# A change to a kernel

A Trainium2 kernel in raw Bass for eight cores. Each change is traced through the code before it is run; then its result is given, and at the end why.

## The inputs

From the reference program:

~~~python
kernel_name = 'mk_prb_d1_jaxref_1024_cd3849'
def setup_inputs(seed: int = 0):
    np.random.seed(seed)
    _w = jnp.asarray
    def _L0_attn_setup():
        import jax, jax.numpy as jnp
        import numpy as np
        D_MODEL = 1024
        D_STATE = 128
        BATCH = 16
        SEQ = 2048
        LN_EPS = 1e-05
        key = jax.random.key(seed)
        ks = jax.random.split(key, 4)
        x = jax.random.normal(ks[0], (BATCH, SEQ, D_MODEL), dtype=jnp.float32)
        A = jax.random.normal(ks[1], (D_STATE, D_STATE), dtype=jnp.float32) * 0.01
        B = jax.random.normal(ks[2], (D_STATE, D_MODEL), dtype=jnp.float32) * 0.01
        C = jax.random.normal(ks[3], (D_MODEL, D_STATE), dtype=jnp.float32) * 0.01
        D = jnp.ones((D_MODEL,), dtype=jnp.float32)
        gamma = jnp.ones((D_MODEL,), dtype=jnp.float32)
        beta = jnp.zeros((D_MODEL,), dtype=jnp.float32)
        return {'x': x, 'A': A, 'B': B, 'C': C, 'D': D, 'gamma': gamma, 'beta': beta}
    _L0_attn_in = _L0_attn_setup()
    def _L0_ffn_setup():
        import jax, jax.numpy as jnp
        import numpy as np
        D_IN, D_HID = (1024, 4096)
        def _ternary(key, shape):
            return jax.random.randint(key, shape, -1, 2).astype(jnp.float32)
        def _tlin(x, w, s):
            return jnp.einsum('bsi,oi->bso', x, w) * s
        key = jax.random.key(seed)
        ks = jax.random.split(key, 12)
        inv = lambda fan: 1.0 / np.sqrt(fan).astype(np.float32)
        return {'x': jax.random.normal(ks[0], (4, 2048, D_IN), dtype=jnp.float32), 'w1_w': _ternary(ks[1], (D_HID, D_IN)), 'w1_s': jax.random.uniform(ks[2], (D_HID,), dtype=jnp.float32) * inv(D_IN), 'w2_w': _ternary(ks[3], (D_HID, D_IN)), 'w2_s': jax.random.uniform(ks[4], (D_HID,), dtype=jnp.float32) * inv(D_IN), 'h1_w': _ternary(ks[5], (D_HID, D_HID)), 'h1_s': jax.random.uniform(ks[6], (D_HID,), dtype=jnp.float32) * inv(D_HID), 'h2_w': _ternary(ks[7], (D_HID, D_HID)), 'h2_s': jax.random.uniform(ks[8], (D_HID,), dtype=jnp.float32) * inv(D_HID), 'w3_w': _ternary(ks[9], (D_IN, D_HID)), 'w3_s': jax.random.uniform(ks[10], (D_IN,), dtype=jnp.float32) * inv(D_HID)}
    _L0_ffn_in = _L0_ffn_setup()
    _d = {
        "L0_attn_x": _L0_attn_in["x"],
        "L0_attn_A": _L0_attn_in["A"],
        "L0_attn_B": _L0_attn_in["B"],
        "L0_attn_C": _L0_attn_in["C"],
        "L0_attn_D": _L0_attn_in["D"],
        "L0_attn_gamma": _L0_attn_in["gamma"],
        "L0_attn_beta": _L0_attn_in["beta"],
        "L0_ffn_w1_w": _L0_ffn_in["w1_w"],
        "L0_ffn_w1_s": _L0_ffn_in["w1_s"],
        "L0_ffn_w2_w": _L0_ffn_in["w2_w"],
        "L0_ffn_w2_s": _L0_ffn_in["w2_s"],
        "L0_ffn_h1_w": _L0_ffn_in["h1_w"],
        "L0_ffn_h1_s": _L0_ffn_in["h1_s"],
        "L0_ffn_h2_w": _L0_ffn_in["h2_w"],
        "L0_ffn_h2_s": _L0_ffn_in["h2_s"],
        "L0_ffn_w3_w": _L0_ffn_in["w3_w"],
        "L0_ffn_w3_s": _L0_ffn_in["w3_s"],
    }
    _x0 = _d["L0_attn_x"]
    _d["L0_attn_x"] = jax.random.normal(jax.random.fold_in(jax.random.key(seed), 1), (16, 2048, 1024), dtype=_x0.dtype)
    del _x0
    return _d
~~~

## The kernel

This version passes the check below. Parts that the changes do not touch are left out, as marked.

~~~python
import numpy as np
import ml_dtypes
import concourse.bass as bass
import concourse.mybir as mybir
from concourse.bass_utils import run_bass_kernel_spmd
F32 = mybir.dt.float32
BF16 = mybir.dt.bfloat16
F16 = mybir.dt.float16
AF = mybir.ActivationFunctionType
OP = mybir.AluOpType
SEQ = 2048
DM = 1024
EPS = 1e-5
NT = 4
T = 1024
HALF = 512
NB = 8
NG = 16
# ... lines 19 to 23 left out
KB = 1024
# ... lines 25 to 30 left out
IN_X = {"B11": (0, 7), "T3": (1, 8), "B21": (2, 9), "B22": (3, 10), "T2": (4, 0), "T1": (5, 4), "T4": (6, 2)}
OUT_C = {"C11": (7, 1), "C12": (8, 3), "C21": (9, 5), "C22": (10, 6)}
TSUM = (("T3", 0, 4), ("T3", 4, 4), ("T3", 8, 4), ("T3", 12, 3),
        ("T2", 0, 4), ("T2", 4, 4), ("T2", 8, 4), ("T1", 0, 4), ("T1", 4, 4),
# ... lines 35 to 41 stand in the diff
W3_FRESH = ("P1", "P6", "P5")
W3_SUM = ("S3", "S2", "S1", "S4")
LEFT = ("P6", "P7", "P4", "P3")
def _build():
# ... lines 46 to 51 left out
    at_d = din("at", [128, 128])
    bt_d = din("bt", [128, DM])
# ... lines 54 to 56 left out
    h1_d = din("h1t", [64, 128, 2048])
# ... lines 58 to 63 left out
    h1_b = dtmp("h1b", [64, 128, 2048], F16)
# ... lines 65 to 67 left out
    r_d = dtmp("rpart", [32, 128, DM], F32)
    at = [1152]
    def place(name, cols, dt, off=None):
        size = cols * (4 if dt == F32 else 2)
        if off is None:
            off = at[0]
            at[0] += (size + 31) // 32 * 32
        return nc.alloc_sbuf_tensor_at(name, [128, cols], dt, offset=off)
# ... lines 76 to 79 left out
    def slot_at(i, off=0):
        return SL + 16 * KB * i + off
    slot_h = [place(f"slh{i}", 8192, F16, slot_at(i)) for i in range(11)]
# ... lines 83 to 86 left out
    cells = (cell_h, cell_b)
# ... lines 88 to 90 left out
    atb = place("atb", 128, BF16)
    eyeb = place("eyeb", 128, F16)
# ... lines 93 to 106 left out
    xnt = place("xnt", 8 * T, F16, slot_at(8))
    xsum = {n: place(f"x{n}", 4 * HALF, F16, slot_at(10, 4 * KB * i)) for i, n in enumerate(("T3", "T2", "T1", "T4"))}
    rb = [place(f"rb{i}", DM, F32, slot_at(7, 4 * KB * i)) for i in range(4)]
    xs = [place(f"xs{i}", DM, F32, slot_at(0 if i < 4 else 7, 4 * KB * (i % 4))) for i in range(8)]
    xnb = [place(f"xnb{i}", DM, F16, slot_at(2, 2 * KB * i)) for i in range(2)]
    btb = place("btb", DM, F16, slot_at(2, 4 * KB))
    tmp = [place(f"tmp{i}", HALF, F32, slot_at(4, 2 * KB * i)) for i in range(4)]
    w3s = place("w3sb", DM, F32, slot_at(4, 8 * KB))
    xs4 = [place(f"xt{i}", DM, F32, slot_at(4, 4 * KB * i)) for i in range(4)]
    w3t = place("w3sc", DM, F32, slot_at(2, 6 * KB))
    s1w = [place(f"s1w{i}", HALF, F32, slot_at(2, 10 * KB + 2 * KB * i)) for i in range(3)] + [s1]
    u2w = [place(f"u2w{i}", HALF, F32, slot_at(5, 2 * KB * i)) for i in range(4)]
    u3w = [place(f"u3w{i}", HALF, F32, slot_at(5, 8 * KB + 2 * KB * i)) for i in range(4)]
# ... lines 120 to 125 stand in the diff
    tb = [place(f"tb{i}", DM, F32, slot_at(3, 8 * KB + 4 * KB * i)) for i in range(2)]
    gbc = place("gbc", DM, F32, slot_at(5, 8 * KB))
    bbc = place("bbc", DM, F32, slot_at(5, 12 * KB))
    d1b = place("d1b", DM, F32, slot_at(6, 8 * KB))
    ctb = place("ctb", DM, BF16, slot_at(6, 12 * KB))
    ps = [nc.alloc_psum_tensor(f"ps{i}", [128, HALF], F32) for i in range(4)]
# ... lines 132 to 137 stand in the diff
    c1, c2, c3, w3c = S("c1"), S("c2"), S("c3"), S("w3c")
    at_in = S("at_in")
    w_st1 = [S(f"w_st1_{i}") for i in range(8)]
    rows_in, ct_in, bt_in, w3s_in = S("rows_in"), S("ct_in"), S("bt_in"), S("w3s_in")
    gb_in = S("gb_in")
    x_in = [S(f"x_in{i}") for i in range(NB)]
# ... lines 144 to 146 left out
    w_st = [S(f"w_st{i}") for i in range(8)]
    r_st = [S(f"r_st{i}") for i in range(2)]
    r_in = [S(f"r_in{i}") for i in range(4)]
    o_st = [S(f"o_st{i}") for i in range(4)]
    mm_1, mm_p, mm_w = (S(n) for n in ("mm_1", "mm_p", "mm_w"))
    mm_t, mm_xb, mm_cs, mm_sc = (S(n) for n in ("mm_t", "mm_xb", "mm_cs", "mm_sc"))
    a_c1, a_gate, a_s1, a_out, a_scan = (S(n) for n in ("a_c1", "a_gate", "a_s1", "a_out", "a_scan"))
    v_con, v_norm, v_br, v_scan, v_fin = (S(n) for n in ("v_con", "v_norm", "v_br", "v_scan", "v_fin"))
    v_l1, v_w1, v_xsum = S("v_l1"), S("v_w1"), S("v_xsum")
    v_wsum, v_tsum, v_acc, v_row = S("v_wsum"), S("v_tsum"), S("v_acc"), S("v_row")
# ... lines 157 to 162 stand in the diff
        return 7 * G + PROD.index(name) + 1
    def n_ws(G, name):
        return 4 * G + ("S3", "S2", "S1", "S4").index(name) + 1
    def n_acc(G, name):
        return 5 * G + ("U2", "U3", "C22", "C21", "C12").index(name) + 1
# ... lines 168 to 176 left out
    def n_gate(t, p, name):
        return 4 * (t * NG + p) + ("C11", "C22", "C21", "C12").index(name) + 1
    def n_g1(t, p, name):
        return 3 * (t * NG + p) + ("H22", "H21", "H12").index(name) + 1
# ... lines 181 to 205 stand in the diff
        return (t * NB + c) * 8 + op
    def n_fin(q, f, i, op):
# ... lines 208 to 237 left out
        return ord_of(t)[4 * (p % 2):4 * (p % 2) + 4]
    def cell_of(t, name, g):
# ... lines 240 to 245 stand in the diff
        return sum(sum(ord_of(i)[j % 8] == c for j in range(w3_units(i))) +
                   (l1_loads(i, c) + h_loads(i, c) if i else 0) for i in range(t))
    def n_cell_l1(t, p, i):
# ... lines 249 to 255 stand in the diff
    def loaded(t, c, n):
        return (w_in if t else w_cast)[c], 16 * n
    def unit_h(name, g):
        return {"a": 2 * g, "e": 2 * g + 1, "b": 2 * (NG + g), "c": 2 * (NG + g) + 1}[name]
# ... lines 260 to 275 left out
    def xb_after(t, k):
        part = norm_part(t, k)
# ... lines 278 to 290 left out
    def load_l1(e, t, p, i):
        c = l1_set(t, p)[i]
        l1_cell_free(e, t, p, i)
        if t == 0:
            dst, src = ((slice(0, DM), slice(0, DM)), (slice(0, 2 * DM), slice(DM, 3 * DM)),
                        (slice(DM, 2 * DM), slice(3 * DM, 4 * DM)))[i]
            e.dma_start(cell_h[c][:, dst], w12_d[p][:, src]).then_inc(w_cast[c], 16)
        else:
            cols = slice(DM if t == 1 and i == 2 else 0, 2 * DM if i < 3 else DM)
            e.dma_start(cell_h[c][:, cols], w12_b[p, i][:, cols]).then_inc(w_in[c], 16)
# ... lines 301 to 311 left out
    def load_h(e, t, lay, g, name):
        G, c = group(t, lay, g), cell_of(t, name, g)
        if lay == 0 and g < 2 and (name != "e" or g == 0):
            n = ord_of(t).index(c)
            e.wait_ge(mm_1, n_1(t, 14 + n // 4, LEFT[n % 4], 1))
            if t < 2:
                e.wait_ge(v_w1, n_w1(t, 14 + n // 4, "S4"))
            if t == 0 and n % 4 < 3:
                e.wait_ge(w_st[c], 16 * 8)
            if t == 1 and n % 4 >= 2:
                e.wait_ge(w_st1[c], 16 * 8)
        elif name == "e":
            e.wait_ge(mm_p, n_p(G - 1, "P2"))
            e.wait_ge(v_wsum, n_ws(G - 1, "S4"))
        else:
            e.wait_ge(mm_p, n_p(G - 2, {"a": "P5", "b": "P7", "c": "P4"}[name]))
        if t == 0 and (lay > 0 or g > 1 or (name == "e" and g > 0)):
            e.wait_ge(w_st[c], 16 * (n_cell_h(0, lay, g, name) - 1))
# ... lines 330 to 335 stand in the diff
    def load_w3(e, t, j):
        c = ord_of(t)[j % 8]
# ... lines 338 to 344 left out
            e.wait_ge(mm_p, n_p(G, {"a": "P5", "b": "P7", "c": "P4", "e": "P2", "d": "P3"}[name]))
        if t == 0 and j == 0:
# ... lines 347 to 353 stand in the diff
            name, kc = W3_PROD[j // 4], j % 4
            src = {"P1": w3_b[kc], "P2": w3_b[4 + kc], "P4": w3_b[12 + kc], "P7": w3_s[0, kc],
                   "P6": w3_s[1, kc], "P5": w3_s[2, kc], "P3": w3_s[3, kc]}[name]
        e.dma_start(cell_b[c][:], src).then_inc(w_in[c], 16)
    def next_h(t, lay, g, ahead):
        n = lay * NG + g + ahead
        return divmod(n, NG) if n < 2 * NG else None
    def sync_program(e):
        def x_load(t, c):
            e.dma_start(xbuf(t, c)[:], x_rows(t, c)).then_inc(x_in[c], 16)
        def branch_load(t, c):
            if c >= 2:
                e.wait_ge(v_br, n_br(t, c - 2, 8))
            e.dma_start(xr[c % 2][:], x_rows(t, c)).then_inc(br_in[c % 2], 16)
# ... lines 368 to 370 left out
        def last_layer_0():
# ... lines 372 to 375 left out
            for q in range(2):
# ... lines 377 to 382 left out
                for f in range(2):
                    for g in range(8):
# ... lines 385 to 393 left out
                        for k in range(2):
                            part = norm_part(0, 2 * j + k)
# ... lines 396 to 398 left out
        def last_layer(t):
# ... lines 400 to 406 left out
            for n, name in enumerate(W3_PROD):
                for k in range(8 * n, 8 * n + 8):
                    part = norm_part(t, k)
# ... lines 410 to 435 left out
        for t in range(NT):
# ... lines 437 to 454 left out
            for lay in range(2):
                for g in range(NG):
# ... lines 457 to 492 left out
                    if t == 1 and lay == 0 and g in (0, 2, 4, 6):
                        if g == 0:
                            e.wait_ge(mm_1, n_1(t, 15, "P3", 1))
                            e.wait_ge(g_l1, n_g1(t, 15, "H12"))
                            for i in range(4):
# ... lines 498 to 508 stand in the diff
                last_layer(t)
        for i in range(4):
            e.wait_ge(o_st[i], 16 * 2 * NT)
    def tensor_program(e):
        def transposes(t, c):
            cc = t * NB + c
            e.wait_ge(*normed_by(t, c))
            if cc == 0:
# ... lines 517 to 526 stand in the diff
            e.wait_ge(*turned_by(t, 4 * f + 3))
            if t == 0 and f == 1:
                e.wait_ge(v_norm, n_xb(0, 0))
            e.wait_ge(bt_in, 16 * (t + 1))
            if t > 0:
                e.wait_ge(v_br, n_br(t - 1, 7, 5))
# ... lines 533 to 538 left out
        def scan(t, n):
            if n == 0:
                e.wait_ge(v_scan, t * 65 + 1)
                e.wait_ge(v_l1, n_v1(t, 15, "C12g"))
                e.wait_ge(at_in, 16)
# ... lines 544 to 547 left out
        def branch(t, c):
            if c == 0:
                e.wait_ge(a_scan, t * 64 + 64)
                e.wait_ge(ct_in, 16 * (t + 1))
                e.wait_ge(v_norm, n_xb(t, 1))
            else:
                e.wait_ge(v_br, n_br(t, c - 1, 3))
            for f in range(2):
                e.matmul(pC[f][:], states[:, HIST + c * 128:HIST + (c + 1) * 128],
                         ctb[:, f * HALF:(f + 1) * HALF], start=True, stop=True).then_inc(mm_cs, 1)
        def product(bank, w, x, first, tail=None):
# ... lines 559 to 566 left out
        def norm_tick(t, k):
            part = norm_part(t, k)
# ... lines 569 to 633 left out
        for t in range(NT):
            for p in range(NG):
# ... lines 636 to 644 left out
                e.wait_ge(*loaded(t, l1_set(t, p)[0], n_cell_l1(t, p, 0)))
# ... lines 646 to 648 left out
                    e.wait_ge(v_l1, n_v1(t, p - 1, "H11"))
                else:
# ... lines 651 to 657 stand in the diff
                    if t > 0:
                        e.wait_ge(v_fin, n_bank_w3(t - 1, 1))
                product1(1, 0, ca, 0, "00", "P1", True)
                if t == 0:
                    e.wait_ge(v_w1, n_w1(t, p, "S2"))
# ... lines 663 to 669 stand in the diff
                if p > 0:
                    e.wait_ge(v_l1, n_v1(t, p - 1, "C21g"))
                product1(1, 1, ca, DM, "T2", "P6", True)
                e.wait_ge(*loaded(t, l1_set(t, p)[1], n_cell_l1(t, p, 1)))
# ... lines 674 to 680 left out
                product1(1, 1, cb, DM, "T3", "P7", False)
                e.wait_ge(*loaded(t, l1_set(t, p)[2], n_cell_l1(t, p, 2)))
                if t < 2:
                    e.wait_ge(v_w1, n_w1(t, p, "S1"))
                if p > 0:
# ... lines 686 to 691 stand in the diff
                product1(1, 2, cc, 0, "T1", "P5", True)
                e.wait_ge(v_l1, n_v1(t, p, "U3"))
                product1(0, 1, cc, DM, "T4", "P4", False)
                e.wait_ge(v_l1, n_v1(t, p, "U3g"))
                product1(1, 1, cc, DM, "T4", "P4", False)
                if t < 2:
                    e.wait_ge(v_w1, n_w1(t, p, "S4"))
                else:
                    e.wait_ge(*loaded(t, l1_set(t, p)[3], n_cell_l1(t, p, 3)))
# ... lines 701 to 705 left out
                    xb(0, p)
            for lay in range(2):
# ... lines 708 to 714 stand in the diff
                            scan(t, scan_step(g, i))
                        if lay == 1 and i == (1 if g else 3) and g < NB:
                            branch(t, g)
                    begin = g == 0
                    e.wait_ge(*loaded(t, cell_of(t, "a", g), n_cell_h(t, lay, g, "a")))
# ... lines 720 to 727 left out
                    if begin and lay == 0:
                        e.wait_ge(v_tsum, n_ts1(t, 14, "T2"))
                    else:
                        e.wait_ge(a_out, n_out(G - 1, "C21"))
                        if begin:
                            e.wait_ge(v_tsum, n_ts2(t, 0, "T2", 14))
# ... lines 734 to 736 left out
                    e.wait_ge(*loaded(t, cell_of(t, "e", g), n_cell_h(t, lay, g, "e")))
# ... lines 738 to 740 left out
                    product(bank_x, A12, X["B21"], False)
                    side(2)
                    e.wait_ge(v_acc, n_acc(G, "U2"))
                    product(bank_y, A21, X["T3"], False)
                    side(3)
# ... lines 746 to 752 stand in the diff
                            e.wait_ge(v_tsum, n_ts2(t, 0, "T1", 15))
                    product(bank_z, A11, X["T1"], True)
# ... lines 755 to 761 stand in the diff
                    e.wait_ge(v_acc, n_acc(G, "C22"))
                    product(bank_z, S24, X["B22"], False)
# ... lines 764 to 768 left out
    def vector_program(e):
        def stats(t, c):
            x, n, cc = xbuf(t, c), bnx[c % 2], t * NB + c
            e.wait_ge(x_in[c], 16 * (t + 1))
            e.bn_stats(n[:, 0:6], x[:, 0:HALF]).then_inc(v_norm, 1)
            e.bn_stats(n[:, 6:12], x[:, HALF:DM]).then_inc(v_norm, 1)
            e.wait_ge(v_norm, n_norm(t, c, 2))
            e.bn_aggr(mv[:, 2 * cc:2 * cc + 2], n[:]).then_inc(v_norm, 1)
        def normed(t, c):
            cc = t * NB + c
# ... lines 779 to 781 left out
            e.tensor_scalar(xnb[c % 2][:], xbuf(t, c)[:], mv[:, 2 * cc:2 * cc + 1], rstd[:, cc:cc + 1],
                            op0=OP.subtract, op1=OP.mult).then_inc(v_norm, 1)
# ... lines 784 to 790 stand in the diff
            if f == 0:
                if t > 0:
                    e.wait_ge(v_scan, t * 65)
                if t % 2 == 0:
                    e.memset(xbb[:, 0:HIST], 0.0).then_inc(v_norm, 1)
                else:
                    e.tensor_copy(xbb[:, 0:HIST], xbb[:, T:T + HIST]).then_inc(v_norm, 1)
# ... lines 798 to 803 stand in the diff
            X = {a: xsum[a][:].rearrange("p (k n) -> p k n", k=4)[:, :, lo] for a in xsum}
            e.wait_ge(*turned_by(t, c))
            e.tensor_tensor(X["T3"], xn[:, 4:8, hi], xn[:, 0:4, hi], op=OP.subtract).then_inc(v_xsum, 1)
            e.wait_ge(v_xsum, n_xsum(t, c, "T3"))
            e.tensor_tensor(X["T2"], X["T3"], xn[:, 0:4, lo], op=OP.add).then_inc(v_xsum, 1)
            e.wait_ge(v_xsum, n_xsum(t, c, "T2"))
            e.tensor_tensor(X["T1"], xn[:, 4:8, hi], X["T2"], op=OP.subtract).then_inc(v_xsum, 1)
            e.tensor_tensor(X["T4"], xn[:, 4:8, lo], X["T2"], op=OP.subtract).then_inc(v_xsum, 1)
        def scan(t, n):
            if n == 0:
                e.wait_ge(v_norm, n_xb(t, 1))
            e.wait_ge(mm_sc, t * 64 + n + 1)
            e.tensor_tensor(sct[:], pS[:, 0:NCHK], scan_view(xbb, HIST - NBURN + n),
                            op=OP.add).then_inc(v_scan, 1)
        def branch(t, c, part):
            cc, s = t * NB + c, c % 2
            x, y, bn = xr[s], tb[s], bny[s]
            if part == 1:
                if c == 0:
                    e.wait_ge(rows_in, 16 * (t + 1))
                    e.tensor_scalar(d1b[:], d1b[:], 1.0, None, op0=OP.add).then_inc(v_row, 1)
                    e.wait_ge(v_row, t + 1)
                e.wait_ge(br_in[s], 16 * (t * 4 + c // 2 + 1))
                if c >= 2:
                    e.wait_ge(r_st[s], 16 * (t * 4 + c // 2))
                e.scalar_tensor_tensor(y[:], x[:], mv[:, 2 * cc:2 * cc + 1], d1b[:],
                                       op0=OP.subtract, op1=OP.mult).then_inc(v_br, 1)
                e.wait_ge(v_br, n_br(t, c, 1))
                for f in range(2):
                    h = slice(f * HALF, (f + 1) * HALF)
                    e.wait_ge(mm_cs, 2 * cc + 1 + f)
                    e.scalar_tensor_tensor(y[:, h], y[:, h], rstd[:, cc:cc + 1], pC[f][:],
                                           op0=OP.mult, op1=OP.add).then_inc(v_br, 1)
            if part == 2:
                e.wait_ge(v_br, n_br(t, c, 3))
                e.bn_stats(bn[:, 0:6], y[:, 0:HALF]).then_inc(v_br, 1)
                e.bn_stats(bn[:, 6:12], y[:, HALF:DM]).then_inc(v_br, 1)
                e.wait_ge(v_br, n_br(t, c, 5))
                e.bn_aggr(mvy[:, 2 * c:2 * c + 2], bn[:]).then_inc(v_br, 1)
            if part == 3:
                e.wait_ge(v_br, n_br(t, c, 6))
                if c == 0:
                    e.wait_ge(gb_in, 32 * (t + 1))
                e.scalar_tensor_tensor(y[:], y[:], mvy[:, 2 * c:2 * c + 1], gbc[:],
                                       op0=OP.subtract, op1=OP.mult).then_inc(v_br, 1)
                e.wait_ge(v_br, n_br(t, c, 7))
                e.wait_ge(g_br, 3 * cc + 3)
                e.scalar_tensor_tensor(y[:], y[:], rsy[:, c:c + 1], x[:],
                                       op0=OP.mult, op1=OP.add).then_inc(v_br, 1)
# ... lines 853 to 860 left out
        def tsum_op(dst, x, y, op, sem):
            e.tensor_tensor(dst, x, y, op=op).then_inc(sem, 1)
        def tsum2(t, lay, lo, hi):
            X = {k: slot_b[v[1]] for k, v in IN_X.items()} if lay == 0 else {k: slot_b[v] for k, v in W3_T.items()}
# ... lines 865 to 892 left out
        def l1_wsum(t, p, part):
            k = l1_set(t, p)
            ca, cb, cc, cd = (cell_h[c] for c in k)
            lo, hi = slice(0, DM), slice(DM, 2 * DM)
            e.wait_ge(*loaded(t, k[0], n_cell_l1(t, p, 0)))
            e.wait_ge(*loaded(t, k[1], n_cell_l1(t, p, 1)))
            e.wait_ge(*loaded(t, k[2], n_cell_l1(t, p, 2)))
            if t == 0 and part == 0:
                e.tensor_tensor(cb[:, hi], ca[:, lo], cb[:, hi], op=OP.subtract).then_inc(v_w1, 1)
                e.wait_ge(v_w1, n_w1(t, p, "S3"))
                e.tensor_tensor(ca[:, hi], cc[:, hi], cb[:, hi], op=OP.subtract).then_inc(v_w1, 1)
# ... lines 904 to 907 left out
            e.tensor_tensor(cc[:, lo], ca[:, hi], ca[:, lo], op=OP.add).then_inc(v_w1, 1)
# ... lines 909 to 914 left out
            e.tensor_tensor(cd[:, lo], cb[:, lo], ca[:, hi], op=OP.subtract).then_inc(v_w1, 1)
        def tsum1(t, k):
            c = slice(k * HALF, (k + 1) * HALF)
            X = {a: slot_h[v[0]] for a, v in IN_X.items()}
            e.wait_ge(g_l1, n_g1(t, k, "H12"))
            e.wait_ge(v_l1, n_v1(t, k, "H11"))
# ... lines 921 to 926 stand in the diff
        def norm_tick(t, k):
            part = norm_part(t, k)
            if part is not None:
                (stats, normed, turned)[part[1]](t + 1, part[0])
            if xb_after(t, k - 2) is not None:
                keep_xb(t + 1, xb_after(t, k - 2))
        def last_layer_0():
            for q in range(2):
                for f in range(2):
                    for g in range(8):
                        for i in range(4):
                            if g == 7:
# ... lines 939 to 944 left out
                                e.tensor_tensor(tmp[i][:], ps[W3BANK[i]][:], w3s[:, h], op=OP.mult).then_inc(v_fin, 1)
                                e.wait_ge(v_fin, n_fin(q, f, i, 1))
                                e.wait_ge(r_in[i], 16 * (q + 1))
                                e.tensor_tensor(rb[i][:, h], rb[i][:, h], tmp[i][:], op=OP.add).then_inc(v_fin, 1)
                            if i % 2 == 1:
                                norm_tick(0, ((q * 2 + f) * 8 + g) * 2 + i // 2)
        def last_layer(t):
            lo, hi = slice(0, HALF), slice(HALF, DM)
            for n, name in enumerate(W3_PROD):
                for i in range(4):
# ... lines 955 to 960 left out
                    if name in ("P6", "P7"):
                        dst = (u2w if name == "P6" else u3w)[i]
                        e.tensor_tensor(dst[:], bank[:], s1w[i][:], op=OP.add).then_inc(v_fin, 1)
# ... lines 964 to 967 left out
                    if name == "P2":
# ... lines 969 to 971 left out
                        e.tensor_tensor(y[:], bank[:], w3t[:, lo], op=OP.mult).then_inc(v_fin, 1)
                        continue
                    add = {"P4": s1w, "P5": u3w, "P3": u2w}[name][i]
# ... lines 975 to 990 stand in the diff
            for p in range(NG):
                lo, hi = spk[:, 32 + p:33 + p], spk[:, 48 + p:49 + p]
# ... lines 993 to 996 left out
                e.tensor_tensor(u2[:], ps[1][:], s1[:], op=OP.add).then_inc(v_l1, 1)
# ... lines 998 to 1001 left out
                e.scalar_tensor_tensor(u2g[:], pS[:], lo, s1lo[:], op0=OP.mult, op1=OP.add).then_inc(v_l1, 1)
# ... lines 1003 to 1011 left out
                e.tensor_tensor(u3[:], ps[1][:], s1[:], op=OP.add).then_inc(v_l1, 1)
# ... lines 1013 to 1021 left out
                e.tensor_tensor(u3[:], ps[2][:], u3[:], op=OP.add).then_inc(v_l1, 1)
                e.wait_ge(mm_1, n_1(t, p, "P5", 1))
                e.wait_ge(v_l1, n_v1(t, p, "U3g"))
                e.scalar_tensor_tensor(u3g[:], pC[0][:], hi, u3g[:], op0=OP.mult, op1=OP.add).then_inc(v_l1, 1)
                e.wait_ge(mm_1, n_1(t, p, "P4", 0))
                e.tensor_tensor(ps[1][:], ps[1][:], s1[:], op=OP.add).then_inc(v_l1, 1)
                e.wait_ge(mm_1, n_1(t, p, "P4", 1))
                e.scalar_tensor_tensor(s1hi[:], pS[:], hi, s1hi[:], op0=OP.mult, op1=OP.add).then_inc(v_l1, 1)
                e.wait_ge(mm_1, n_1(t, p, "P3", 0))
                e.tensor_tensor(ps[2][:], ps[2][:], u2[:], op=OP.add).then_inc(v_l1, 1)
# ... lines 1032 to 1036 left out
                e.scalar_tensor_tensor(u2g[:], pC[0][:], lo, u2g[:], op0=OP.mult, op1=OP.add).then_inc(v_l1, 1)
                if t == 0 and p < 2:
                    keep_xb(0, p)
                if t > 0 and p == 8:
                    e.wait_ge(mm_cs, 2 * t * NB)
                    e.memset(states[:], 0.0).then_inc(v_scan, 1)
            if t == 0:
                sub3(0, 0, 0)
# ... lines 1045 to 1058 stand in the diff
                            w3_sum(g // 2 - 1, i - 2)
# ... lines 1060 to 1066 stand in the diff
                            e.wait_ge(w_st1[6], 16 * 8)
                    e.tensor_tensor(S24[:], A22[:], A21[:], op=OP.subtract).then_inc(v_wsum, 1)
                    if not (lay == 0 and g == 0):
# ... lines 1070 to 1075 stand in the diff
                        tsum2(t, lay, 3, 4)
                    side(0)
                    e.wait_ge(mm_p, n_p(G, "P1"))
                    e.wait_ge(v_wsum, n_ws(G, "S2"))
                    if t == 0:
                        e.wait_ge(w_st[cell_of(0, "a", g)], 16 * n_cell_h(0, lay, g, "a"))
                    e.tensor_tensor(A11[:], S24[:], A11[:], op=OP.add).then_inc(v_wsum, 1)
# ... lines 1083 to 1087 left out
                    e.tensor_tensor(u2[:], bank_y[:], s1[:], op=OP.add).then_inc(v_acc, 1)
                    e.wait_ge(*loaded(t, cell_of(t, "e", g), n_cell_h(t, lay, g, "e")))
                    e.tensor_tensor(S24[:], A12[:], S24[:], op=OP.subtract).then_inc(v_wsum, 1)
                    if (lay == 0 or t > 0) and g in (4, 8, 12):
# ... lines 1092 to 1097 stand in the diff
                        e.wait_ge(a_out, n_out(G - 1, "C22"))
                    e.tensor_tensor(u3[:], bank_y[:], s1[:], op=OP.add).then_inc(v_acc, 1)
# ... lines 1100 to 1107 left out
                    e.tensor_tensor(u3[:], bank_z[:], u3[:], op=OP.add).then_inc(v_acc, 1)
# ... lines 1109 to 1112 left out
                    e.tensor_tensor(bank_y[:], bank_y[:], s1[:], op=OP.add).then_inc(v_acc, 1)
# ... lines 1114 to 1118 left out
            e.tensor_tensor(bank_z[:], bank_z[:], u2[:], op=OP.add).then_inc(v_acc, 1)
# ... lines 1120 to 1124 left out
    def scalar_program(e):
# ... lines 1126 to 1128 left out
        def normed_0(c):
# ... lines 1130 to 1132 left out
            e.activation(xnb[c % 2][:], xs[c][:], AF.Identity, bias=nmr[:, c:c + 1],
                         scale=rstd[:, c:c + 1]).then_inc(a_nm, 1)
# ... lines 1135 to 1146 stand in the diff
                lo, hi = spk[:, p:p + 1], spk[:, NG + p:NG + p + 1]
                e.wait_ge(mm_1, n_1(t, p, "P1", 0))
                if p > 0:
                    e.wait_ge(v_l1, n_v1(t, p - 1, "C21"))
                elif t == 0:
                    e.wait_ge(c1, 16)
                e.activation(s1[:], ps[0][:], AF.Copy).then_inc(a_c1, 1)
# ... lines 1154 to 1156 left out
                e.activation(s1lo[:], ps[3][:], AF.Copy, scale=spk[:, 32 + p:33 + p]).then_inc(a_c1, 1)
                if p > 0:
                    e.wait_ge(g_l1, n_g1(t, p - 1, "H21"))
                e.activation(s1hi[:], ps[3][:], AF.Copy, scale=spk[:, 48 + p:49 + p]).then_inc(a_c1, 1)
# ... lines 1161 to 1163 left out
                e.activation(gate["C11"][:], ps[0][:], AF.Silu, scale=lo).then_inc(a_gate, 1)
# ... lines 1165 to 1167 left out
                e.activation(gate["C22"][:], u3[:], AF.Silu, scale=hi).then_inc(a_gate, 1)
# ... lines 1169 to 1175 left out
                e.activation(gate["C12"][:], ps[2][:], AF.Silu, scale=lo).then_inc(a_gate, 1)
# ... lines 1177 to 1179 left out
            for lay in range(2):
                C = {k: slots[1][v[lay]] for k, v in OUT_C.items()}
                for g in range(NG):
# ... lines 1183 to 1192 left out
                    e.activation(s1[:], bank_x[:], AF.Copy).then_inc(a_s1, 1)
# ... lines 1194 to 1196 left out
                    if lay == 1 and g == 8:
                        for i in range(2):
# ... lines 1199 to 1204 stand in the diff
                    e.wait_ge(v_acc, n_acc(G, "C22"))
                    e.activation(C["C22"][:, col], u3[:], AF.Gelu, scale=sc2).then_inc(a_out, 1)
# ... lines 1207 to 1213 left out
            if t > 0:
                for i in range(4):
                    e.wait_ge(mm_w, n_w7(t, "P1", i))
                    e.activation(s1w[i][:], ps[W3BANK[i]][:], AF.Copy).then_inc(a_w3, 1)
    def gpsimd_program(e):
        def rstd_of(t, c):
            cc = t * NB + c
            e.wait_ge(v_norm, n_norm(t, c, 3))
            e.tensor_scalar(ve[:, cc:cc + 1], mv[:, 2 * cc + 1:2 * cc + 2], EPS, None,
                            op0=OP.add).then_inc(g_norm, 1)
# ... lines 1224 to 1229 left out
        def branch(t, c, part):
            cc, s = t * NB + c, c % 2
            if part == 1:
                e.wait_ge(v_br, n_br(t, c, 1))
                if c == 0:
                    e.wait_ge(gb_in, 32 * (t + 1))
                e.tensor_tensor(xr[s][:], xr[s][:], bbc[:], op=OP.add).then_inc(g_br, 1)
            if part == 2:
                e.wait_ge(v_br, n_br(t, c, 6))
                e.tensor_scalar(vey[:, c:c + 1], mvy[:, 2 * c + 1:2 * c + 2], EPS, None,
                                op0=OP.add).then_inc(g_br, 1)
                e.wait_ge(g_br, 3 * cc + 2)
                e.tensor_tensor(rsy[:, c:c + 1], vey[:, c:c + 1], mhalf[:], op=OP.pow).then_inc(g_br, 1)
# ... lines 1243 to 1251 left out
        def last_layer(t):
            for n, name in enumerate(W3_PROD):
                for i in range(4):
                    for k in (8 * n + 2 * i, 8 * n + 2 * i + 1):
                        part = norm_part(t, k)
                        if part is not None and part[1] == 0:
                            rstd_of(t + 1, part[0])
                    if name in ("P2", "P4", "P5", "P3"):
# ... lines 1260 to 1265 left out
                        e.tensor_tensor(rbw[c][:, h], rbw[c][:, h], tmpw[i % 2][:], op=OP.add).then_inc(g_fin, 1)
        e.dma_start(eyeb[:], eye_d).then_inc(c3, 16)
# ... lines 1268 to 1282 stand in the diff
                    load_l1(e, 0, p + 2, 0)
                    load_l1(e, 0, p + 2, 1)
                if t == 0 and p == NG - 2:
                    load_h(e, 0, 0, 0, "a")
                    load_h(e, 0, 0, 0, "b")
                if t == 0 and p == NG - 1:
                    load_h(e, 0, 0, 1, "b")
                    load_h(e, 0, 0, 1, "a")
# ... lines 1291 to 1300 stand in the diff
                gated(t, p, "H12", u2g, 1)
            for lay in range(2):
# ... lines 1303 to 1387 left out
~~~

## The check

Each version is built for the chip and then run in the instruction-level simulator with its race detector on. The run must end, and the outputs must be finite and agree with the reference within bounds. A version can fail by a data race, a semaphore race, a deadlock, NaN or inf, wrong values, a read of memory that it has not written, or a refusal by the build. The simulator fills memory that was never written with NaN and refuses most reads of bytes that still belong to an earlier tile. The race detector takes semaphore waits and drains, with what follows from them, as order. Queue order serves between TensorE's matmuls and transposes, except in the row-tile case below; on another engine it does not order a compute instruction's write after an earlier compute instruction's read, whatever the distance. It also counts as data races, when nothing orders them, two engines on one PSUM bank and 32-partition quadrant, reads included; two matmuls from different row tiles of one tiling mode into one bank and quadrant; and two Pool instructions in which different Q7 cores both read or both write the same 16 partitions, the cores being counted from each operand's start partition. A wait on an engine's compute instruction covers its earlier compute instructions. Most reads of SBUF or PSUM bytes last written under another tensor's name are refused, padding included.

## Change 1, to the kernel above

~~~diff
--- before.py
+++ after.py
@@ -35,7 +35,6 @@
         ("T2", 12, 3), ("T1", 8, 4), ("T4", 0, 4), ("T4", 4, 4),
         ("T4", 8, 4), ("T1", 12, 3), ("T4", 12, 3),
         ("T3", 15, 1), ("T2", 15, 1), ("T1", 15, 1), ("T4", 15, 1))
-NTS = 4 * NG + len(TSUM)
 W3_T = {"B11": 1, "T3": 3, "B21": 5, "B22": 6, "T2": 7, "T1": 0, "T4": 9}
 W3_PROD = ("P1", "P2", "P6", "P7", "P4", "P5", "P3")
 W3_X = {"P1": 1, "P2": 5, "P6": 7, "P7": 3, "P4": 9, "P5": 0, "P3": 6}
@@ -120,6 +119,7 @@
     rbw = [place(f"rbw{i}", DM, F32, slot_at(1 if i < 4 else 7, 4 * KB * (i % 4))) for i in range(8)]
     tmpw = (u2, u3)
     w3q = {n: place(f"w3q{n}", 2048, BF16, slot_at(7 + i, 12 * KB)) for i, n in enumerate(("A11", "A12", "A21", "A22"))}
+    cell_0c = place("wc0c", 2048, F16, slot_at(7, 4 * KB))
     s1lo, u2g, u3g, s1hi = (place(n, HALF, F32, slot_at(9, 2 * KB * i)) for i, n in enumerate(("s1lo", "u2g", "u3g", "s1hi")))
     gate = {n: place(f"gate{n}", HALF, F32, slot_at(9, 8 * KB + 2 * KB * i)) for i, n in enumerate(("C11", "C22", "C21", "C12"))}
     xr = [place(f"xr{i}", DM, F32, slot_at(1, 8 * KB + 4 * KB * i)) for i in range(2)]
@@ -132,6 +132,7 @@
     pT = nc.alloc_psum_tensor("pT", [128, DM], F16)
     pS = nc.alloc_psum_tensor("pS", [128, HALF], F32)
     pC = [nc.alloc_psum_tensor(f"pC{i}", [128, HALF], F32) for i in range(2)]
+    pT0 = pC[1].bitcast(F16)
     bank_x, bank_y, bank_z = ps[0], ps[1], ps[2]
     l1_banks = ((ps[0], ps[1], ps[2]), (ps[3], pS, pC[0]))
     S = nc.alloc_semaphore
@@ -157,6 +158,7 @@
     a_nm, a_tr = S("a_nm"), S("a_tr")
     g_norm, g_br, g_l1, g_fin = S("g_norm"), S("g_br"), S("g_l1"), S("g_fin")
     rw_in = [S(f"rw_in{i}") for i in range(8)]
+    c0_in, c0_st = S("c0_in"), S("c0_st")
     q_in, q_st, v_q, a_w3 = S("q_in"), S("q_st"), S("v_q"), S("a_w3")
     PROD = ("P1", "P6", "P2", "P7", "P5", "P4", "P3")
     def n_p(G, name):
@@ -181,25 +183,31 @@
     def n_w1(t, p, name):
         return 4 * p + ("S3", "S2", "S1", "S4").index(name) + 1 if t == 0 else 4 * NG + 2 * p + ("S1", "S4").index(name) + 1
     def n_xsum(t, c, name):
-        return 16 * t + 4 * (c - 4) + ("T3", "T2", "T1", "T4").index(name) + 1
+        return 8 + 16 * (t - 1) + 4 * (c - 4) + ("T3", "T2", "T1", "T4").index(name) + 1
+    def n_xsum0(c, name):
+        return {"T3": 1, "T2": 2, "T1": 5, "T4": 6}[name] + (2 if c == 6 else 0)
     def ts_base(t):
-        return t * NTS + max(0, t - 1) * len(TSUM)
+        return 58 + 104 * (t - 1) if t else 0
     def n_ts1(t, k, name):
-        return ts_base(t) + 4 * k + ("T3", "T2", "T1", "T4").index(name) + 1
+        if t == 0 and k < NG - 1 and name in ("T1", "T4"):
+            return 36 if name == "T1" else 38
+        return ts_base(t) + (4 if t else 2) * k + ("T3", "T2", "T1", "T4").index(name) + 1
     def n_ts2(t, lay, name, k):
-        return ts_base(t) + 4 * NG + lay * len(TSUM) + [i for i, (s, lo, n) in enumerate(TSUM) if s == name and lo <= k < lo + n][0] + 1
+        return ts_base(t) + (4 * NG if t else 38) + lay * len(TSUM) + [i for i, (s, lo, n) in enumerate(TSUM) if s == name and lo <= k < lo + n][0] + 1
     def n_norm(t, c, op):
         if t == 0:
             return c * 3 + op
-        return 30 + (t - 1) * 43 + c * 5 + op + (2 if c > 4 or (c == 4 and op > 3) else 0)
+        return 32 + (t - 1) * 43 + c * 5 + op + (2 if c > 4 or (c == 4 and op > 3) else 0)
     def n_xb(t, f):
-        return 30 + (t - 1) * 43 + (25 if f == 0 else 43) if t else 29 + f
+        return 32 + (t - 1) * 43 + (25 if f == 0 else 43) if t else 31 + f
     def n_rstd(t, c):
         return 3 * NB + 2 * ((t - 1) * NB + c + 1) if t else 3 * c + 3
     def normed_by(t, c):
         return (v_norm, n_norm(t, c, 4)) if t else (a_nm, c + 1)
     def turned_by(t, c):
-        return (v_norm, n_norm(t, c, 5)) if t else (a_tr, c + 1) if c < 5 else (v_norm, 3 * NB + c - 4)
+        return (v_norm, n_norm(t, c, 5)) if t else (a_tr, c + 1) if c < 3 else (v_norm, 3 * NB + c - 2)
+    def turn_bank(t, c):
+        return pT0 if t == 0 and c % 2 else pT
     def xb_bank(t, f):
         return pC[f if t else 1]
     def n_br(t, c, op):
@@ -240,6 +248,10 @@
         return CELL[PAR[t]][name][g % 2]
     def l1_loads(t, c):
         return 8 if ord_of(t).index(c) % 4 < 3 or t >= 2 else 0
+    def ahead(t, c):
+        return 1 if t == 0 and c == cell_of(0, "c", 0) else 0
+    def h_cell(t, lay, g, name):
+        return cell_0c if (t, lay, g, name) == (0, 0, 0, "c") else cells[lay][cell_of(t, name, g)]
     def h_loads(t, c):
         return 32 if c == cell_of(t, "e", 0) else 0 if c == cell_of(t, "d", 0) else 16
     def before(t, c):
@@ -249,7 +261,7 @@
         return before(t, l1_set(t, p)[i]) + p // 2 + 1
     def n_cell_h(t, lay, g, name):
         c = cell_of(t, name, g)
-        return before(t, c) + l1_loads(t, c) + h_loads(t, c) // 2 * lay + (g if name == "e" else g // 2) + 1
+        return before(t, c) + l1_loads(t, c) + h_loads(t, c) // 2 * lay + (g if name == "e" else g // 2) + 1 - ahead(t, c)
     def n_cell_w3(t, j):
         c = ord_of(t)[j % 8]
         return before(t, c) + (l1_loads(t, c) + h_loads(t, c) if t else 0) + j // 8 + 1
@@ -330,6 +342,10 @@
         src = ((h1_d, h2_d) if t == 0 else (h1_b, h2_b))[lay]
         e.dma_start(cells[lay][c][:], src[unit_h(name, g)]).then_inc((w_in if t else w_cast)[c], 16)
     def store_h(e, lay, g, name):
+        if (lay, g, name) == (0, 0, "c"):
+            e.wait_ge(c0_in, 16)
+            e.dma_start(h1_b[unit_h("c", 0)], cell_0c[:]).then_inc(c0_st, 16)
+            return
         c = cell_of(0, name, g)
         e.wait_ge(w_cast[c], 16 * n_cell_h(0, lay, g, name))
         e.dma_start((h1_b, h2_b)[lay][unit_h(name, g)], cells[lay][c][:]).then_inc(w_st[c], 16)
@@ -347,7 +363,7 @@
             e.wait_ge(w3c, 16 * 16)
             for i in range(8):
                 if l1_loads(0, i) + h_loads(0, i) > 0:
-                    e.wait_ge(w_st[i], 16 * (l1_loads(0, i) + h_loads(0, i)))
+                    e.wait_ge(w_st[i], 16 * (l1_loads(0, i) + h_loads(0, i) - ahead(0, i)))
         if t == 0:
             src = w3_b[j % 16]
         else:
@@ -498,11 +514,11 @@
                                 e.wait_ge(o_st[i], 32)
                         for i, n in enumerate(("A11", "A12", "A21", "A22")):
                             e.dma_start(w3q[n][:], w3_b[4 * i + g // 2]).then_inc(q_in, 16)
-                    if lay == 1 and g < NB:
-                        e.wait_ge(v_br, n_br(t, g, 8))
-                        e.dma_start(r_d[t * NB + g], tb[g % 2][:]).then_inc(r_st[g % 2], 16)
-                        if g + 2 < NB:
-                            branch_load(t, g + 2)
+                    for c in (() if lay == 0 or g >= NB else (g,) if t > 0 or g > 1 else (0, 1) if g else ()):
+                        e.wait_ge(v_br, n_br(t, c, 8))
+                        e.dma_start(r_d[t * NB + c], tb[c % 2][:]).then_inc(r_st[c % 2], 16)
+                        if c + 2 < NB:
+                            branch_load(t, c + 2)
             if t == 0:
                 last_layer_0()
             else:
@@ -517,10 +533,12 @@
                 e.wait_ge(c3, 16)
             elif c == 0:
                 e.wait_ge(*turned_by(t - 1, 7))
-            else:
+            elif t > 0:
                 e.wait_ge(*turned_by(t, c - 1))
+            elif c > 1:
+                e.wait_ge(*turned_by(0, c - 2))
             for j in range(8):
-                i = e.transpose(pT[:, j * 128:(j + 1) * 128], xnb[c % 2][:, j * 128:(j + 1) * 128], eyeb[:])
+                i = e.transpose(turn_bank(t, c)[:, j * 128:(j + 1) * 128], xnb[c % 2][:, j * 128:(j + 1) * 128], eyeb[:])
                 if j == 7:
                     i.then_inc(mm_t, 1)
         def xb(t, f):
@@ -651,7 +669,8 @@
                     if t > 0:
                         e.wait_ge(v_norm, n_xb(t, 1))
                     else:
-                        e.wait_ge(a_tr, 4)
+                        e.wait_ge(a_tr, 3)
+                        e.wait_ge(*turned_by(0, 3))
                     if t > 0:
                         e.wait_ge(v_fin, n_bank_w3(t - 1, 0))
                     product1(0, 0, ca, 0, "00", "P1", True)
@@ -663,7 +682,7 @@
                 if p > 0:
                     e.wait_ge(a_gate, n_gate(t, p - 1, "C21"))
                 else:
-                    e.wait_ge(v_xsum, n_xsum(t, 7, "T4"))
+                    e.wait_ge(v_xsum, n_xsum(t, 7, "T4") if t else n_xsum0(6, "T2"))
                     if t > 0:
                         e.wait_ge(v_fin, n_bank_w3(t - 1, 2))
                 product1(0, 1, ca, DM, "T2", "P6", True)
@@ -686,6 +705,8 @@
                     e.wait_ge(a_gate, n_gate(t, p - 1, "C12"))
                 elif t > 0:
                     e.wait_ge(v_fin, n_bank_w3(t - 1, 3))
+                else:
+                    e.wait_ge(v_xsum, n_xsum0(6, "T4"))
                 product1(0, 2, cc, 0, "T1", "P5", True)
                 if p > 0:
                     e.wait_ge(v_l1, n_v1(t, p - 1, "C12g"))
@@ -708,7 +729,7 @@
                 X = {k: slots[lay][v[lay]] for k, v in IN_X.items()}
                 for g in range(NG):
                     G = group(t, lay, g)
-                    A11, A21, A22 = (cells[lay][cell_of(t, n, g)] for n in "abc")
+                    A11, A21, A22 = (h_cell(t, lay, g, n) for n in "abc")
                     S24, A12 = (cells[lay][cell_of(t, n, g)] for n in "de")
                     def side(i):
                         if lay == 0 and scan_step(g, i) is not None:
@@ -746,7 +767,7 @@
                     e.wait_ge(v_wsum, n_ws(G, "S1"))
                     if begin and lay == 0:
                         e.wait_ge(a_gate, n_gate(t, 15, "C12"))
-                        e.wait_ge(v_tsum, n_ts1(t, 15, "T1"))
+                        e.wait_ge(v_tsum, n_ts1(t, 15 if t else 0, "T1"))
                     else:
                         e.wait_ge(a_out, n_out(G - 1, "C12"))
                         if begin:
@@ -755,7 +776,7 @@
                     side(4)
                     e.wait_ge(v_acc, n_acc(G, "U3"))
                     if begin:
-                        e.wait_ge(v_tsum, n_ts2(t, 0, "T4", 15) if lay else n_ts1(t, 15, "T4"))
+                        e.wait_ge(v_tsum, n_ts2(t, 0, "T4", 15) if lay else n_ts1(t, 15 if t else 0, "T4"))
                     product(bank_y, A22, X["T4"], False)
                     side(5)
                     e.wait_ge(v_wsum, n_ws(G, "S4"))
@@ -784,7 +805,7 @@
         def turned(t, c):
             e.wait_ge(mm_t, t * NB + c + 1)
             e.tensor_copy(xnt[:].rearrange("p (k n) -> p k n", k=8)[:, :, c * 128:(c + 1) * 128],
-                          pT[:].rearrange("p (k n) -> p k n", k=8)).then_inc(v_norm, 1)
+                          turn_bank(t, c)[:].rearrange("p (k n) -> p k n", k=8)).then_inc(v_norm, 1)
             if t > 0 and c >= 4:
                 x_sums(t, c)
         def keep_xb(t, f):
@@ -798,6 +819,20 @@
                 e.wait_ge(v_norm, n_xb(t, 0) - 1)
             e.wait_ge(mm_xb, t * 2 + f + 1)
             e.tensor_copy(xbb[:, HIST + f * HALF:HIST + (f + 1) * HALF], xb_bank(t, f)[:]).then_inc(v_norm, 1)
+        def x_sums_0(c, part):
+            xn = xnt[:].rearrange("p (k n) -> p k n", k=8)
+            lo, hi = slice((c - 4) * 128, (c - 2) * 128), slice(c * 128, (c + 2) * 128)
+            X = {a: xsum[a][:].rearrange("p (k n) -> p k n", k=4)[:, :, lo] for a in xsum}
+            if part == 0:
+                e.wait_ge(*turned_by(0, 2))
+                e.wait_ge(*turned_by(0, c + 1))
+                e.tensor_tensor(X["T3"], xn[:, 4:8, hi], xn[:, 0:4, hi], op=OP.subtract).then_inc(v_xsum, 1)
+                e.wait_ge(v_xsum, n_xsum0(c, "T3"))
+                e.tensor_tensor(X["T2"], X["T3"], xn[:, 0:4, lo], op=OP.add).then_inc(v_xsum, 1)
+            else:
+                e.wait_ge(v_xsum, n_xsum0(c, "T2"))
+                e.tensor_tensor(X["T1"], xn[:, 4:8, hi], X["T2"], op=OP.subtract).then_inc(v_xsum, 1)
+                e.tensor_tensor(X["T4"], xn[:, 4:8, lo], X["T2"], op=OP.subtract).then_inc(v_xsum, 1)
         def x_sums(t, c):
             xn = xnt[:].rearrange("p (k n) -> p k n", k=8)
             lo, hi = slice((c - 4) * 128, (c - 3) * 128), slice(c * 128, (c + 1) * 128)
@@ -921,6 +956,8 @@
             tsum_op(X["T3"][:, c], X["B22"][:, c], X["T3"][:, c], OP.subtract, v_tsum)
             e.wait_ge(v_tsum, n_ts1(t, k, "T3"))
             tsum_op(X["T2"][:, c], X["T3"][:, c], X["B11"][:, c], OP.add, v_tsum)
+            if t == 0 and k < NG - 1:
+                return
             e.wait_ge(v_tsum, n_ts1(t, k, "T2"))
             tsum_op(X["T1"][:, c], X["B22"][:, c], X["T2"][:, c], OP.subtract, v_tsum)
             tsum_op(X["T4"][:, c], X["B21"][:, c], X["T2"][:, c], OP.subtract, v_tsum)
@@ -975,16 +1012,25 @@
                     e.tensor_tensor(y[:], bank[:], add[:], op=OP.add).then_inc(v_fin, 1)
                     e.wait_ge(v_fin, n_fin7(t, name, i))
                     e.tensor_tensor(y[:], y[:], w3t[:, lo if name == "P3" else hi], op=OP.mult).then_inc(v_fin, 1)
+        def tsum1_rest(name):
+            X = {a: slot_h[v[0]] for a, v in IN_X.items()}
+            e.wait_ge(v_tsum, n_ts1(0, 15, "T2"))
+            for lo, hi in ((0, 8), (8, NG - 1)):
+                c = slice(lo * HALF, hi * HALF)
+                tsum_op(X[name][:, c], X["B22" if name == "T1" else "B21"][:, c], X["T2"][:, c], OP.subtract, v_tsum)
         e.memset(mhalf[:], -0.5).then_inc(v_con, 1)
         e.memset(states[:], 0.0).then_inc(v_scan, 1)
         for c in range(NB):
             stats(0, c)
-        x_sums(0, 4)
-        for c in range(5, NB):
+        for c in range(3, NB):
             turned(0, c)
-            x_sums(0, c)
             if c == 5:
                 l1_wsum(0, 0, 0)
+            if c == 6:
+                x_sums_0(4, 0)
+        x_sums_0(6, 0)
+        x_sums_0(4, 1)
+        x_sums_0(6, 1)
         for t in range(NT):
             if t < 2:
                 l1_wsum(t, 0, 1)
@@ -1045,14 +1091,16 @@
             for lay in range(2):
                 for g in range(NG):
                     G = group(t, lay, g)
-                    A11, A21, A22 = (cells[lay][cell_of(t, n, g)] for n in "abc")
+                    A11, A21, A22 = (h_cell(t, lay, g, n) for n in "abc")
                     S24, A12 = (cells[lay][cell_of(t, n, g)] for n in "de")
                     def side(i):
                         if lay == 0 and scan_step(g, i) is not None:
                             scan(t, scan_step(g, i))
-                        at_part = {3: 1, 4: 2, 6: 3} if g else {4: 1, 5: 2} if t else {5: 1, 6: 2}
-                        if lay == 1 and g == 1 and i == 0:
+                        at_part = {3: 1, 4: 2, 6: 3} if g else {4: 1, 5: 2} if t else {}
+                        if lay == 1 and g == 1 and t > 0 and i == 0:
                             branch(t, 0, 3)
+                        if lay == 1 and g == 1 and t == 0 and i < 3:
+                            branch(t, 0, i + 1)
                         if lay == 1 and g < NB and i in at_part:
                             branch(t, g, at_part[i])
                         if t == 1 and lay == 0 and g in (2, 4, 6, 8) and 2 <= i < 6:
@@ -1060,7 +1108,10 @@
                     if G > 0 and not (lay == 0 and g == 0):
                         e.wait_ge(mm_p, n_p(G - 1, "P3"))
                     e.wait_ge(v_wsum, n_ws(G, "S3"))
-                    e.wait_ge(*loaded(t, cell_of(t, "c", g), n_cell_h(t, lay, g, "c")))
+                    if t + lay + g > 0:
+                        e.wait_ge(*loaded(t, cell_of(t, "c", g), n_cell_h(t, lay, g, "c")))
+                    else:
+                        e.wait_ge(c0_in, 16)
                     if lay == 0 and g == 0:
                         e.wait_ge(mm_1, n_1(t, 15, "P3", 1))
                         if t == 1:
@@ -1070,6 +1121,8 @@
                         e.tensor_tensor(bank_z[:], bank_z[:], u2[:], op=OP.add).then_inc(v_acc, 1)
                     if lay == 0 and g == 0:
                         tsum1(t, 15)
+                        if t == 0:
+                            tsum1_rest("T1")
                     if lay == 1 and g == 0:
                         tsum2(t, 0, 16, 20)
                     if (lay == 0 or t > 0) and g == 15:
@@ -1092,6 +1145,8 @@
                         tsum2(t, lay, g // 4 - 1, g // 4)
                     if (lay == 0 or t > 0) and g == 15:
                         tsum2(t, lay, 6, 9)
+                    if t == 0 and lay == 0 and g == 0:
+                        tsum1_rest("T4")
                     side(2)
                     e.wait_ge(mm_p, n_p(G, "P7"))
                     if G > 0:
@@ -1135,12 +1190,12 @@
         def turned_0(c):
             e.wait_ge(mm_t, c + 1)
             e.activation(xnt[:].rearrange("p (k n) -> p k n", k=8)[:, :, c * 128:(c + 1) * 128],
-                         pT[:].rearrange("p (k n) -> p k n", k=8), AF.Copy).then_inc(a_tr, 1)
+                         turn_bank(0, c)[:].rearrange("p (k n) -> p k n", k=8), AF.Copy).then_inc(a_tr, 1)
         normed_0(0)
         for c in range(NB):
             if c + 1 < NB:
                 normed_0(c + 1)
-            if c < 5:
+            if c < 3:
                 turned_0(c)
         for t in range(NT):
             for p in range(NG):
@@ -1199,6 +1254,8 @@
                             e.wait_ge(r_st[i], 16 * (t * 4 + 4))
                     if t == 1 and lay == 0 and g == 12:
                         e.wait_ge(q_st, 256)
+                    if t == 0 and lay == 0 and g == 4:
+                        e.wait_ge(c0_st, 16)
                     e.activation(C["C11"][:, col], bank_x[:], AF.Gelu, scale=sc).then_inc(a_out, 1)
                     side(2)
                     side(3)
@@ -1268,15 +1325,12 @@
         e.wait_ge(v_con, 1)
         for c in range(NB):
             rstd_of(0, c)
-            if c == 3:
-                for i in range(3):
-                    load_l1(e, 0, 0, i)
-            if c == 5:
-                e.dma_start(btb[:], bt_d).then_inc(bt_in, 16)
-            if c == 6:
-                e.dma_start(atb[:], at_d).then_inc(at_in, 16)
+            if 3 <= c < 6:
+                load_l1(e, 0, 0, c - 3)
+        e.dma_start(btb[:], bt_d).then_inc(bt_in, 16)
         for i in range(3):
             load_l1(e, 0, 1, i)
+        e.dma_start(atb[:], at_d).then_inc(at_in, 16)
         for t in range(NT):
             for p in range(NG):
                 if t == 0 and p < NG - 2:
@@ -1291,10 +1345,11 @@
                 gated(t, p, "H22", u3g, 3)
                 if t == 0 and p < NG - 2:
                     load_l1(e, 0, p + 2, 2)
-                if t == 0 and p == NG - 2:
-                    load_h(e, 0, 0, 0, "c")
                 if t == 0 and p == NG - 1:
                     load_h(e, 0, 0, 1, "c")
+                if t == 0 and p == 10:
+                    e.wait_ge(a_nm, NB)
+                    e.dma_start(cell_0c[:], h1_d[unit_h("c", 0)]).then_inc(c0_in, 16)
                 gated(t, p, "H21", s1hi, 2)
                 if t == 0 and p == NG - 2:
                     load_h(e, 0, 0, 0, "e")
~~~

### Trace

1. Hunks in order.
- `NTS` goes; `cell_0c` (2048 F16, slot 7 bytes 4–8 KiB) appears.
- `pT0` is `pC[1].bitcast(F16)`; `c0_in` and `c0_st` are new.
- Counts are rewritten for v_xsum, v_tsum, v_norm and turned_by; `turn_bank`, `ahead` and `h_cell` are added.
- `store_h` and `load_w3` are adjusted for the one moved unit.
- SP branch stores at t=0 are regrouped, and TensorE waits are rewritten.
- DVE gains `x_sums_0` and `tsum1_rest`, and branch 0 of t=0 moves to g=1.
- ACT turns c<3, and waits c0_st at g=4. Pool loads are reordered.

2. v_norm at t=0. Eight `stats` give 24. `turned(0,c)` for c=3..7 gives 25..29, and `3*NB+c-2` gives 25 for c=3 and 29 for c=7. `keep_xb(0,0)` adds the memset (30) and copy (31); `keep_xb(0,1)` adds 32. `n_xb(0,f)=31+f` matches, the memset wait is 30, and t=1 starts at 32. Consistent.

3. Transpose ping-pong. Even c uses pT, odd c uses pC[1], each 2 KiB, one bank. c=0 and c=1 need no turn; c=2 waits a_tr 1, c=3 a_tr 2, c=4 a_tr 3, c=5 v_norm 25, c=7 v_norm 27. Each waits for the last reader of its own bank. ACT on pT (c=2) and DVE on pC[1] (c=3) are different banks. Order: `normed_0(c+1)` precedes `turned_0(c)`; transpose c needs normed c and turn c-2, so no cycle shows. The inner waits of `normed_0` are left out.

4. Does `xb(0,0)` overwrite pC[1] before turn 7 is read? `xb` itself waits only turn 3. But `xb(0,p)` follows the p=0 products, where TensorE waited `n_xsum0(6,"T4")` = 8; DVE issues that sum after `turned(0,7)`, and a wait on an engine's compute instruction covers its earlier compute ones. The printed p=0 path puts that wait ahead.

5. x_sums_0. Emission order is (4,0): 1,2; (6,0): 3,4; (4,1): 5,6; (6,1): 7,8. `n_xsum0` returns T3 1, T2 2, T1 5, T4 6, plus 2 for c=6. Part (4,0) runs after turn 6, waiting a_tr 3 and v_norm 27; it reads columns 0–255 and 512–767, which are c 0, 1, 4, 5. Part (6,0) reads 256–511 and 768–1023, waiting v_norm 29. The T2 product waits 4, T1 and T4 products wait 8. The t=1 base is 8, the total. The first product's `a_tr` 3 and turn 3 cover c=0..3.

6. Same-engine reads on DVE: part 1 waits `n_xsum0(c,"T2")`, T2 waits T3. Present.

7. v_tsum at t=0. k=0..14 give 2 each (30), k=15 gives T3 31, T2 32, T1 33, T4 34; rest T1 35, 36; rest T4 37, 38. `n_ts1` returns 36 and 38 for k<15, and 33, 34 for k=15. `TSUM` has 20 entries, so t=0 ends at 58 and later t add 64+40 = 104; `ts_base(1)=58`, `ts_base(2)=162`. No `tsum2` falls between the two rests: at lay 0 g=0 none of the printed conditions holds. Consistent.

8. Are T1 and T4 complete before TensorE reads them? Their products wait 36 and 38, past chunk 15 and chunks 0–14. The rest reads B21, B22 and T2: `tsum1(0,15)` waited `n_g1(15,"H12")`, which follows every Pool gate, and `tsum1_rest` waits T2 at 32. The T4 rest stands before `side(2)` of g=0 and waits nothing that needs T4, so no cycle.

9. cell_0c bytes. They earlier held xs5, written by the x DMA, read by DVE stats and ACT `normed_0(5)`. The load at p=10 waits `a_nm` 8, and Pool's `rstd_of(7)` waited all stats. The next writer is C11 of layer 0 in slot 7: column g is 1 KiB, so bytes 4–8 KiB are g=4..7. ACT waits `c0_st` 16 at g=4; TensorE's group 0 and, through it, DVE's read are behind the group 4 product. Layer 0 writes no earlier column there.

10. Who reads it? DVE waits `c0_in` before `S24 = A22 - A21`; TensorE's A22 product comes after DVE's S4 and U3 of the group. Same name throughout. Nothing printed writes A22; the S3 sum (`sub3`) is left out, but layer 1's counterpart combines only A11 and A21.

11. The displaced cell. Its first t=0 layer load is now g=2: `n_cell_h` = l1+1+1-1 = l1+1, the true count. That load waits `mm_p` for group 0's P4, after every layer 1 product, and w_st 16·l1, after the layer 1 stores. So the waits that left with `load_h(e, 0, 0, 0, "c")` are replaced. In layer 1, l1+8+0+1-1 = l1+8; seven layer-0 loads precede, so it is the eighth. `load_w3` subtracts the same one. For t>0 `before` excludes t=0's cast loads.

12. h1_b's unit is stored under c0_st. Later readers of h1_b do not wait it directly, but ACT's wait precedes a_out for g=4, then TensorE, mm_p and the loader. Ordered by chain.

13. Branch 0 at t=0. DVE runs parts 1, 2, 3 at sides 0, 1, 2 of g=1, then branch 1 at sides 3, 4, 6; v_br keeps its order. TensorE's `branch(0,1)` at side 1 of g=1 waits v_br 3, produced at DVE's side 0, which needs only earlier groups' products. SP at g=1 stores 0, reloads xr0, then waits branch 1; branch 2 at g=2 gets its load and r_st.

14. Could Pool hang here? Its `branch(0,0,·)` calls are unprinted. If they stand at g=0, Pool stalls until DVE's g=1 side 1. The "e" load of g=1, if placed after them, is needed by DVE only after `u2`; side 1's place on DVE is also left out. No printed line makes a cycle.

15. Startup loads. btb now follows all rstd, still guarded by `bt_in`; atb by `at_in`. DVE's `l1_wsum(0,0,0)` waits weights issued during rstd 3..5, and all stats precede it, so Pool can reach them. The bitcast of a PSUM tensor keeps 128×2 KiB, and 2-byte transposes into aligned even runs are legal.

16. Weighing: counts close on every semaphore. The riskiest new access is cell_0c in slot 7, closed by `a_nm` 8 before and `c0_st` 16 after; the residual risk is the unprinted Pool order around branch 0. The forecast is that the version passes.

Verdict before the run: it passes the check (chance of passing: 82 in 100).

### Result

The version passed the check.

## Why change 1 passed

A near version failed with a data race:

~~~text
PsumBankConflict: PSUM bank conflict (core 0): DVE READ(ps3) and the earlier PE WRITE(ps3) both use PSUM bank 3, partitions 0-31, and nothing orders them: the earlier instruction is PE instruction #72 and engine DVE is only synchronized with PE instructions through #64.
Prior Instruction I-2638 :  PE Matmult out=[dt.float32@ps3_set:[[512, 128], [1, 512]]] in=[dt.float16@xnt_102_set+3072:[[8192, 128], [1, 512]], dt.float16@wch0_65_set+896:[[2048, 128], [1, 128]]] start_tensor_calc=False stop_tensor_calc=True tile_size=(128, 128) tile_position=(0, 0)  update:S[mm_1]++1
[cut]
~~~

From that version to this one:

~~~diff
--- before.py
+++ after.py
@@ -131,7 +131,7 @@
     ps = [nc.alloc_psum_tensor(f"ps{i}", [128, HALF], F32) for i in range(4)]
     pT = nc.alloc_psum_tensor("pT", [128, DM], F16)
-    pT0 = ps[3].bitcast(F16)
     pS = nc.alloc_psum_tensor("pS", [128, HALF], F32)
     pC = [nc.alloc_psum_tensor(f"pC{i}", [128, HALF], F32) for i in range(2)]
+    pT0 = pC[1].bitcast(F16)
     bank_x, bank_y, bank_z = ps[0], ps[1], ps[2]
     l1_banks = ((ps[0], ps[1], ps[2]), (ps[3], pS, pC[0]))
~~~

The change was most fragile in the choice of bank for the odd start-up transposes. `turn_bank` sends them to `pT0`, and DVE reads `pT0` in `turned(0, 3)`, `turned(0, 5)` and `turned(0, 7)`. The only turns that TensorE's printed waits name when it opens p=0 are those of `e.wait_ge(a_tr, 3)` and `e.wait_ge(*turned_by(0, 3))`. Transpose 7 has itself waited for `turned(0, 5)`, so of these reads only `turned(0, 7)` may still be open when the first products run.

The near version had `pT0 = ps[3].bitcast(F16)`, and `l1_banks` makes `ps[3]` the target of `product1(1, 0, ca, 0, "00", "P1", True)`. The message fits: eight chunks of eight transposes end at #64, and two four-matmul products would end at #72, a write of ps3 with `stop_tensor_calc=True` that increments `mm_1`. The DVE read, synchronized through #64, is that of `turned(0, 7)`, the only read of `pT0` that waits for the eighth `mm_t`.

Here `pT0 = pC[1].bitcast(F16)`. `pC[1]` is not in `l1_banks`; its next printed TensorE writer is `xb(0, 0)`, after the p=0 products and so after `n_xsum0(6, "T4")` = 8, an increment DVE issues after `turned(0, 7)`.

The rule, in the check and the message, is that two engines on one PSUM bank and quadrant must be ordered; the Trainium skill's PSUM page calls it a hardware collision.

The trace in hindsight. Step 4 decided it: it named the later writer of `pC[1]` and closed it with the count 8 behind `turned(0,7)`. It did not set `pC[1]` against `l1_banks`, which is what the near version got wrong. Step 16 ranked `cell_0c` as the riskiest access instead. Step 10 rested on the left-out body of `sub3`, step 3 on the inner waits of `normed_0`, and step 14 on Pool's unprinted branch calls; the pass settles these doubts for the simulator.

To carry over. When a PSUM tensor is aliased as a second transpose buffer, list every product that writes that bank and check that each is ordered behind the last turn that reads it, by its own wait or an earlier one of TensorE, not merely behind the turns whose data it needs.
